# A change to a kernel

A Trainium2 kernel in Tile for eight cores. Each change is traced through the code before it is run; then its result is given, and at the end why.

## The reference

~~~python
import numpy as np
import jax
import jax.numpy as jnp
def _softmax(x, axis=-1):
    return jax.nn.softmax(x, axis=axis)
def _gelu(x):
    return jax.nn.gelu(x, approximate=True)
def _silu(x):
    return jax.nn.silu(x)
def _sigmoid(x):
    return jax.nn.sigmoid(x)
def _layernorm(x, axis=-1, eps=1e-5):
    m = jnp.mean(x, axis=axis, keepdims=True)
    v = jnp.var(x, axis=axis, keepdims=True)
    return (x - m) / jnp.sqrt(v + eps)
def _scatter_add(tgt, idx, src, axis=0):
    return tgt.at[idx].add(src)
def _segment_sum(src, seg, n):
    return jax.ops.segment_sum(src, seg, n)
kernel_name = 'mk_adj_resnorm_d4_adj_512_45ee3c'
def setup_float32(seed: int = 0):
    np.random.seed(seed)
    _w = jnp.asarray
    def _rec_inputs():
        import jax
        import jax.numpy as jnp
        _gk = jax.random.key(0)
        x = 4.136e-05 + 0.9999 * jax.random.normal(jax.random.fold_in(_gk, 1), (2708, 512), jnp.float32)
        _a = jax.random.bernoulli(jax.random.fold_in(_gk, 2), 0.00295421, (2708, 2708))
        _a = jnp.logical_or(_a, jnp.swapaxes(_a, -1, -2))
        _af = _a.astype(jnp.float32)
        adj = _af
        return x, adj
    x, adj = _rec_inputs()
    def _L0_gnn_setup():
        import jax, jax.numpy as jnp
        import numpy as np
        N = 16384
        D_IN = 512
        D_OUT = 512
        AVG_DEG = 32.0
        key = jax.random.key(0)
        k1, k2, k3, k4 = jax.random.split(key, 4)
        p = AVG_DEG / N
        adjacency = (jax.random.uniform(k1, (N, N)) < p).astype(jnp.float32)
        adjacency = jnp.maximum(adjacency, adjacency.T)
        node_degree = jnp.sum(adjacency, axis=1, keepdims=True) + 1.0
        x = jax.random.normal(k2, (N, D_IN), dtype=jnp.float32)
        W = jax.random.normal(k3, (D_IN, D_OUT), dtype=jnp.float32) * (1.0 / np.sqrt(D_IN))
        b = jax.random.normal(k4, (D_OUT,), dtype=jnp.float32) * 0.01
        return {'x': x, 'adjacency': adjacency, 'node_degree': node_degree, 'W': W, 'b': b}
    _L0_gnn_all = _L0_gnn_setup()
    _L0_gnn_in = {k: v for k, v in _L0_gnn_all.items() if k in ('W', 'b', )}
    del _L0_gnn_all
    def _L1_gnn_setup():
        import jax, jax.numpy as jnp
        import numpy as np
        EPS = 1e-08
        key = jax.random.key(0)
        k1, k2, k3, k4 = jax.random.split(key, 4)
        N, IN, OUT = (8192, 512, 512)
        x = jax.random.normal(k1, (N, IN), dtype=jnp.float32)
        adj = jax.random.uniform(k2, (N, N), dtype=jnp.float32)
        W = jax.random.normal(k3, (OUT, IN), dtype=jnp.float32) * (1.0 / np.sqrt(IN))
        b = jax.random.normal(k4, (OUT,), dtype=jnp.float32) * 0.01
        return {'x': x, 'adj': adj, 'W': W, 'b': b}
    _L1_gnn_all = _L1_gnn_setup()
    _L1_gnn_in = {k: v for k, v in _L1_gnn_all.items() if k in ('W', 'b', )}
    del _L1_gnn_all
    def _L2_gnn_setup():
        import jax, jax.numpy as jnp
        import numpy as np
        N = 8192
        D = 512
        L = 2
        NEG_SLOPE = 0.01
        def _gat_layer(x, W, adj):
            proj = x @ W
            Wh, Ws = jnp.split(proj, 2, axis=-1)
            scores = Wh @ Ws.T
            a = jax.nn.softmax(scores, axis=-1) * adj
            out = a @ Wh
            out = out + x
            return jax.nn.leaky_relu(out, NEG_SLOPE)
        key = jax.random.key(0)
        k1, k2, k3 = jax.random.split(key, 3)
        inputs = jax.random.normal(k1, (N, D), dtype=jnp.float32)
        adj = jax.random.randint(k2, (N, N), 0, 2).astype(jnp.float32)
        W_stack = jax.random.normal(k3, (L, D, 2 * D), dtype=jnp.float32) * (1.0 / np.sqrt(D))
        return {'inputs': inputs, 'adj': adj, 'W_stack': W_stack}
    _L2_gnn_all = _L2_gnn_setup()
    _L2_gnn_in = {k: v for k, v in _L2_gnn_all.items() if k in ('W_stack', )}
    del _L2_gnn_all
    def _L3_gnn_setup():
        import jax, jax.numpy as jnp
        import numpy as np
        N = 8192
        D_IN = 512
        HEADS = 8
        DPH = 512 // HEADS
        EDGE_P = 0.01
        key = jax.random.key(0)
        k1, k2, k3 = jax.random.split(key, 3)
        H = jax.random.normal(k1, (N, D_IN), dtype=jnp.float32)
        adj = (jax.random.uniform(k2, (N, N)) < EDGE_P).astype(jnp.float32)
        limit = float(np.sqrt(6.0 / (D_IN + DPH)))
        W = jax.random.uniform(k3, (HEADS, D_IN, DPH), jnp.float32, -limit, limit)
        b = jnp.zeros((HEADS, DPH), jnp.float32)
        return {'H': H, 'adj': adj, 'W': W, 'b': b}
    _L3_gnn_all = _L3_gnn_setup()
    _L3_gnn_in = {k: v for k, v in _L3_gnn_all.items() if k in ('W', 'b', )}
    del _L3_gnn_all
    return {
        "x": x,
        "adj": adj,
        "L0_gnn_W": _L0_gnn_in["W"],
        "L0_gnn_b": _L0_gnn_in["b"],
        "L1_gnn_W": _L1_gnn_in["W"],
        "L1_gnn_b": _L1_gnn_in["b"],
        "L2_gnn_W_stack": _L2_gnn_in["W_stack"],
        "L3_gnn_W": _L3_gnn_in["W"],
        "L3_gnn_b": _L3_gnn_in["b"],
    }
def reference_float32(x, adj, L0_gnn_W, L0_gnn_b, L1_gnn_W, L1_gnn_b, L2_gnn_W_stack, L3_gnn_W, L3_gnn_b):
    import jax
    import jax.numpy as jnp
    def _L0_gnn_ref(x, adjacency, node_degree, W, b):
        import jax, jax.numpy as jnp
        import numpy as np
        N = 16384
        D_IN = 512
        D_OUT = 512
        AVG_DEG = 32.0
        n = adjacency.shape[0]
        a_hat = adjacency + jnp.eye(n, dtype=adjacency.dtype)
        dinv = jax.lax.rsqrt(node_degree)
        a_norm = dinv * a_hat * dinv
        pooled = a_norm @ x + x
        return jax.nn.relu(pooled @ W + b)
    def _L1_gnn_ref(x, adj, W, b):
        import jax, jax.numpy as jnp
        import numpy as np
        EPS = 1e-08
        deg = adj.sum(axis=1)
        dis = (deg + EPS) ** (-0.5)
        a_norm = dis[:, None] * adj * dis[None, :]
        h = a_norm @ x
        return h @ W.T + b
    def _L2_gnn_ref(inputs, adj, W_stack):
        import jax, jax.numpy as jnp
        import numpy as np
        N = 8192
        D = 512
        L = 2
        NEG_SLOPE = 0.01
        def _gat_layer(x, W, adj):
            proj = x @ W
            Wh, Ws = jnp.split(proj, 2, axis=-1)
            scores = Wh @ Ws.T
            a = jax.nn.softmax(scores, axis=-1) * adj
            out = a @ Wh
            out = out + x
            return jax.nn.leaky_relu(out, NEG_SLOPE)
        x = inputs
        for l in range(W_stack.shape[0]):
            x = _gat_layer(x, W_stack[l], adj)
        return x
    def _L3_gnn_ref(H, adj, W, b):
        import jax, jax.numpy as jnp
        import numpy as np
        N = 8192
        D_IN = 512
        HEADS = 8
        DPH = 512 // HEADS
        EDGE_P = 0.01
        H_ = jnp.einsum('nd,hde->hne', H, W)
        out = jnp.einsum('nm,hme->hne', adj, H_) + b[:, None, :]
        return jnp.transpose(out, (1, 0, 2)).reshape(H.shape[0], HEADS * DPH)
    deg = jnp.maximum((adj != 0).astype(jnp.float32).sum(-1), 1.0)
    x = _layernorm(x + _L0_gnn_ref(x, adj, deg[..., None], L0_gnn_W, L0_gnn_b), axis=-1)
    x = _layernorm(x + _L1_gnn_ref(x, adj, L1_gnn_W, L1_gnn_b), axis=-1)
    x = _layernorm(x + _L2_gnn_ref(x, adj, L2_gnn_W_stack), axis=-1)
    x = _layernorm(x + _L3_gnn_ref(x, adj, L3_gnn_W, L3_gnn_b), axis=-1)
    return x
def setup_inputs():
    return {k: jnp.asarray(v).astype(jnp.bfloat16) for k, v in setup_float32(0).items()}
def reference(**inputs):
    out = reference_float32(**{k: v.astype(jnp.float32) for k, v in inputs.items()})
    return jax.tree.map(lambda v: v.astype(jnp.bfloat16), out)
~~~

## The kernel

This version passes the check below.

~~~python
from concourse import bass, mybir
from concourse.replica_groups import get_cc_xor_peer_info
BF = mybir.dt.bfloat16
F32 = mybir.dt.float32
OP = mybir.AluOpType
ACT = mybir.ActivationFunctionType
AX = mybir.AxisListType
ET = mybir.EngineType
NN = 2708
D = 512
R8 = 8
Q = 113
QP = 114
QM = 112
NS = 7
NT = 3
NO = Q * NT
NP = NO * R8
GROUPS = [list(range(8))]
NK = NS * NT
NM = QM * NT * R8
NL = NN - NM
ROWS = "R p f -> S p R f"
def input_shard_spec():
    return {}
def kernel(tc, ins, outs):
    nc = tc.nc
    x_d, a_d = ins["x"], ins["adj"]
    out = outs[0]
    pid = nc.sync.partition_id()
    start = nc.s_assert_within(pid * 336, 0, 2352, skip_runtime_bounds_check_because="a core index is at most 7")
    last2 = nc.s_assert_within(
        (pid & 3) + NM + 16, 0, NN - 1, skip_runtime_bounds_check_because="a core index is at most 7")
    with (
        tc.sbuf_pool(name="sb", bufs=1) as sb,
        tc.psum_pool(name="ps", bufs=8) as ps,
        tc.manual_schedule(engines={ET.PE, ET.Pool, ET.DVE, ET.Activation, ET.SP}),
    ):
        uid = [0]
        def nm_(p):
            uid[0] += 1
            return "%s_%d" % (p, uid[0])
        def bank(shape, dt=F32):
            return ps.tile(shape, dt, tag="b", name=nm_("bk"))
        def S(shape, dt=BF, tag=None, name="t"):
            n = nm_(name)
            return sb.tile(shape, dt, tag=tag or n, name=n)
        def blk(b, n):
            return b[:, 0:n * QP].rearrange("p (a b) -> p a b", a=n)[:, :, 0:Q]
        tails = [S([128, D]) for _ in range(4)]
        nc.vector.memset(tails[0][:], 0.0)
        anat = [S([Q, NN], tag=tg) for tg in ("p0", "p1", "bigC0")]
        xtail = S([128, D])
        nc.gpsimd.memset(xtail[:], 0.0)
        xs = [S([128, NS, D], tag="bigA%d" % t) for t in range(NT)]
        xp = x_d[0:NM, :].rearrange("(p s) f -> p (s f)", s=NK)
        def tail_row(m, t):
            return m[bass.ds(last2, 1), :] if t == 2 else m[bass.ds(pid + (NM + 8 * t), 1), :]
        def load_a(rt):
            nc.sync.dma_start(
                out=anat[rt][0:QM, :],
                in_=a_d[bass.ds(start, 336), :].rearrange("(q t) c -> t q c", t=NT)[rt])
            nc.sync.dma_start(out=anat[rt][QM:Q, :], in_=tail_row(a_d, rt))
        def load_x(eng, j, s0=0, s1=NS):
            eng.dma_start(
                out=xs[j][:, s0:s1, :].rearrange("p s f -> p (s f)"),
                in_=xp[:, (NS * j + s0) * D:(NS * j + s1) * D])
        load_x(nc.scalar, 0, 0, 2)
        load_a(0)
        load_a(1)
        load_x(nc.sync, 0, 2, NS)
        load_a(2)
        load_x(nc.sync, 1, 0, 4)
        load_x(nc.sync, 1, 4, NS)
        wsl = S([64, 2, D])
        whsl, w1sl = S([128, D]), S([64, D])
        wst = ins["L2_gnn_W_stack"][:, :, :]
        nc.sync.dma_start(out=whsl[:], in_=wst.rearrange("l f e -> (l f) e")[bass.ds(pid * 128, 128), 0:D])
        nc.sync.dma_start(out=w1sl[:], in_=ins["L1_gnn_W"][bass.ds(pid * 64, 64), :])
        nc.sync.dma_start(
            out=wsl[:], in_=wst[:, bass.ds(pid * 64, 64), D:2 * D].rearrange("l f e -> f l e"))
        load_x(nc.sync, 2)
        nc.sync.dma_start(out=xtail[:NL, :], in_=x_d[NM:NN, :])
        xown = S([Q, NT, D])
        nc.sync.dma_start(
            out=xown[0:QM, :, :], in_=x_d[bass.ds(start, 336), :].rearrange("(q t) f -> q t f", t=NT))
        for t in range(NT):
            nc.sync.dma_start(out=xown[QM:Q, t, :], in_=tail_row(x_d, t))
        w0 = S([128, 4, D])
        nc.sync.dma_start(out=w0[:], in_=ins["L0_gnn_W"][:, :].rearrange("(c p) o -> p c o", p=128))
        b0, b1, b3 = S([Q, D]), S([Q, D]), S([Q, D])
        nc.sync.dma_start(out=b0[:], in_=ins["L0_gnn_b"][:].partition_broadcast(Q))
        nc.sync.dma_start(out=b1[:], in_=ins["L1_gnn_b"][:].partition_broadcast(Q))
        wh = [S([128, 4, D]) for l in range(2)]
        w3 = S([128, 4, 8, 64])
        def late_loads():
            nc.gpsimd.memset(b3[0:1, 0:1], 0.0)
            nc.sync.dma_start(
                out=b3[:], in_=ins["L3_gnn_b"][:, :].rearrange("h e -> (h e)").partition_broadcast(Q))
            for l in range(2):
                nc.sync.dma_start(out=wh[l][:], in_=wst[l, :, 0:D].rearrange("(c p) o -> p c o", p=128))
            for h in range(8):
                nc.sync.dma_start(
                    out=w3[:, :, h, :], in_=ins["L3_gnn_W"][h, :, :].rearrange("(c p) e -> p c e", p=128))
        nc.scalar.preload_act_table_set("natural_log_exp_and_others")
        ident = S([128, 128])
        nc.gpsimd.memset(ident[:], 1.0)
        nc.gpsimd.affine_select(
            out=ident[:], in_=ident[:], compare_op=OP.is_equal, fill=0.0, base=0,
            pattern=[[-1, 128]], channel_multiplier=1,
        )
        eps = S([128, 2], F32)
        nc.gpsimd.memset(eps[:, 0:1], 1e-5)
        nc.gpsimd.memset(eps[:, 1:2], 1e-8)
        atail = S([128, NT, Q])
        nc.gpsimd.memset(atail[:], 0.0)
        ptl = S([128, NT, Q])
        nc.gpsimd.memset(ptl[:], 0.0)
        for tl in tails[1:]:
            nc.gpsimd.memset(tl[:], 0.0)
        def warm(n):
            b = bank([128, 512])
            for i in range(n):
                nc.tensor.matmul(
                    b[:], lhsT=tails[0][:, 0:128], rhs=tails[0][:], start=(i == 0), stop=(i == n - 1),
                    skip_group_check=True)
        warm(10)
        at = [S([128, NS, NT, Q]) for t in range(NT)]
        deg, degm, dinv, rsum, dis, dg = (S([Q, NT], F32) for _ in range(6))
        diag = S([Q, NT, Q])
        junks = S([Q, 4, NP], tag="gt")
        def transpose_a(rt):
            av = anat[rt][:, 0:NM].rearrange("q (p s) -> q s p", s=NK)
            for t in range(NT):
                b = bank([128, 1024], BF)
                for s in range(NS):
                    nc.tensor.transpose(
                        b[:, s * QP:s * QP + Q], av[:, NT * s + t, :], ident[:Q, :Q])
                if t == 2:
                    nc.tensor.transpose(
                        b[:NL, NS * QP:NS * QP + Q], anat[rt][:, NM:NN], ident[:Q, :Q])
                    nc.vector.tensor_copy(atail[:NL, rt, :], b[:NL, NS * QP:NS * QP + Q])
                if t == 1:
                    nc.scalar.copy(at[t][:, :, rt, :], blk(b, NS))
                else:
                    nc.vector.tensor_copy(at[t][:, :, rt, :], blk(b, NS))
        def degrees(rt):
            c = slice(rt, rt + 1)
            nc.vector.tensor_scalar(
                out=junks[:, rt, 0:NN], in0=anat[rt][:], scalar1=0.0, scalar2=None,
                op0=OP.not_equal, op1=OP.add, accum_out=deg[:, c])
            nc.vector.tensor_scalar(out=degm[:, c], in0=deg[:, c], scalar1=1.0, scalar2=None, op0=OP.max)
            nc.vector.tensor_scalar(out=dg[:, c], in0=degm[:, c], scalar1=1.0, scalar2=None, op0=OP.add)
            nc.vector.tensor_scalar(
                out=diag[:, rt, :], in0=ident[:Q, :Q], scalar1=dg[:, c], scalar2=None, op0=OP.mult)
            nc.vector.reciprocal(dinv[:, c], degm[:, c])
            nc.scalar.activation(
                out=junks[:, 3, 0:NN], in_=anat[rt][:], func=ACT.Copy, accum_out=rsum[:, c])
        def agg(acc, rt, xk, xtl, ak, atl, ts, s0=0, s1=NS, first=False, last=False, fs=range(4)):
            for t in (ts if isinstance(ts, tuple) else (ts,)):
                for s in range(s0, s1) if t < NT else (0,):
                    for f in fs:
                        fsl = slice(f * 128, (f + 1) * 128)
                        lhsT = xk[t][:, s, fsl] if t < NT else xtl[:, fsl]
                        rhs = ak[t][:, s, rt, :] if t < NT else atl[:, rt, :]
                        two = isinstance(acc, list)
                        o = acc[f // 2][:, (f % 2) * Q:(f % 2) * Q + Q] if two else acc[:, f * Q:(f + 1) * Q]
                        nc.tensor.matmul(
                            o, lhsT=lhsT, rhs=rhs,
                            start=(first and s == 0 and (f % 2 == 0 if two else f == 0)),
                            stop=(last and (f % 2 == 1 if two else f == 3)), skip_group_check=True)
        def evac(acc, rt):
            g = S([128, 4, Q], tag="aggT%d" % rt)
            nc.scalar.copy(g[:].rearrange("p a b -> p (a b)"), acc[:, 0:4 * Q])
            return g
        def agg_end(acc, rt, between, *args):
            g = S([128, 4, Q], tag="aggT%d" % rt)
            for h in range(2):
                agg(acc[h:h + 1] * 2, rt, *args, (NT - 1, NT), last=True, fs=(2 * h, 2 * h + 1))
                nc.scalar.copy(g[:, 2 * h:2 * h + 2, :].rearrange("p a b -> p (a b)"), acc[h][:, 0:2 * Q])
                if h == 0:
                    between()
            return g
        def proj(g, w, p=None):
            fresh = p is None
            p = bank([Q, 512]) if fresh else p
            for f in range(4):
                rhs = w[:, f]
                o = p[:] if len(rhs.shape) == 2 else p[:].rearrange("q (r o) -> q r o", r=R8)
                nc.tensor.matmul(
                    o, lhsT=g[:, f, :], rhs=rhs, start=(fresh and f == 0), stop=(f == 3), skip_group_check=True)
            return p
        st = S([Q, NT, 6], F32)
        mv = S([Q, NT, 2], F32)
        rs = S([Q, NT], F32)
        def ln_stats(y, rt):
            nc.vector.bn_stats(out=st[:, rt, :], in_=y)
            nc.vector.bn_aggr(out=mv[:, rt, :], in_=st[:, rt, :])
        def rstd(rt):
            nc.scalar.activation(out=rs[:, rt:rt + 1], in_=mv[:, rt, 1:2], func=ACT.Ln, bias=eps[:Q, 0:1])
            nc.scalar.activation(out=rs[:, rt:rt + 1], in_=rs[:, rt:rt + 1], func=ACT.Exp, scale=-0.5)
        def norm(o, y, rt, sc=None, eng=None):
            (eng or nc.vector).tensor_scalar(
                out=o, in0=y, scalar1=mv[:, rt, 0:1],
                scalar2=(rs[:, rt:rt + 1] if sc is None else sc),
                op0=OP.subtract, op1=OP.mult)
        def ytile(rt):
            return S([Q, D], F32, tag="y%d" % rt)
        def res(which):
            return [S([Q, D], F32, tag="%s%d" % (which, rt)) for rt in range(NT)]
        def big(which):
            return [S([128, NS, D], tag="big%s%d" % (which, t)) for t in range(NT)]
        def bigT():
            return S([128, NT, R8, 4, Q], tag="gt")
        def xrow(rt):
            return S([Q, D], tag="xr%d" % rt)
        def make_xT(xr, rt):
            b = bank([128, 1024], BF)
            for f in range(4):
                nc.tensor.transpose(b[:, f * QP:f * QP + Q], xr[:, f * 128:(f + 1) * 128], ident[:Q, :Q])
            o = S([128, 4, Q], tag="xTo%d" % rt)
            nc.scalar.copy(o[:], blk(b, 4))
            return o
        def send_rows(cc, g, tl, xr, rt, sem):
            n = cc.remote_dma_broadcast_einops(
                g[rt][:], xr[0:QM, :], remote_sem=sem, repeat="R (a s) f -> S (R a) s f", sizes=dict(a=16))
            n += cc.remote_dma_broadcast_einops(
                tl[rt * 8:(rt + 1) * 8, :], xr[QM:Q, :], remote_sem=sem, repeat="R p f -> S (R p) f")
            return n
        def share_row(cc, g, tl, xr, rt, sem):
            n = send_rows(cc, g, tl, xr, rt, sem)
            cc.wait_inc(sem, n, acquire=[g[rt][:], tl[rt * 8:(rt + 1) * 8, :]])
        def send_T(cc, gT, xT, rt, sem):
            return cc.remote_dma_broadcast_einops(
                gT[:, rt, :, :, :].rearrange("p r f q -> p r (f q)"), xT[:].rearrange("p f q -> p (f q)"),
                remote_sem=sem, repeat=ROWS)
        a0 = (xs, xtail, at, atail)
        accs = {}
        def agg0(rt, j, s0=0, s1=NS, first=False):
            for s in range(s0, s1):
                k = NS * j + s
                for f in range(4):
                    nc.tensor.matmul(
                        accs[rt][:, f * Q:(f + 1) * Q], lhsT=xs[j][:, s, f * 128:(f + 1) * 128],
                        rhs=at[k % NT][:, k // NT, rt, :], start=(first and s == 0 and f == 0), stop=False,
                        skip_group_check=True)
        def fin0(rt):
            agg(accs[rt], rt, *a0, NT)
            for f in range(4):
                nc.tensor.matmul(
                    accs[rt][:, f * Q:(f + 1) * Q], lhsT=xown[:, rt, f * 128:(f + 1) * 128],
                    rhs=diag[:, rt, :], start=False, stop=(f == 3), skip_group_check=True)
            return evac(accs[rt], rt)
        g1 = big("B")
        x1 = res("ra")
        sc1 = S([Q, NT], F32)
        mfull = S([128, 2, 4, R8, 64])
        whT = S([128, R8, D], tag="bigC1")
        w1g = S([128, R8, 256], tag="pT0")
        w1T = w1g[:].rearrange("p r (c o) -> p c r o", c=4)
        cm = tc.collective(replica_groups=GROUPS, shared_outs=[g[:] for g in g1] + [tails[0][:], mfull[:], whT[:], w1g[:]], sems=5)
        cc = cm.__enter__()
        inc = []
        ys = []
        ys = {}
        def post0(rt, p):
            y = ys[rt] = ytile(rt)
            nc.vector.scalar_tensor_tensor(
                out=y[:], in0=p[:], scalar=dinv[:, rt:rt + 1], in1=b0[:], op0=OP.mult, op1=OP.add)
            nc.vector.scalar_tensor_tensor(
                out=y[:], in0=y[:], scalar=0.0, in1=xown[:, rt, :], op0=OP.max, op1=OP.add)
            ln_stats(y[:], rt)
        def post0b(rt):
            rstd(rt)
            nc.vector.tensor_tensor(out=sc1[:, rt:rt + 1], in0=rs[:, rt:rt + 1], in1=dis[:, rt:rt + 1], op=OP.mult)
            xr = xrow(rt)
            norm(xr[:], ys[rt][:], rt, sc1[:, rt:rt + 1])
            share_row(cc, g1, tails[0], xr, rt, cc.sems[rt])
        transpose_a(0)
        transpose_a(1)
        accs[0] = bank([128, 512])
        agg0(0, 0, first=True)
        degrees(0)
        accs[1] = bank([128, 512])
        agg0(1, 0, 0, 4, first=True)
        transpose_a(2)
        degrees(1)
        degrees(2)
        nc.scalar.activation(out=dis[:], in_=rsum[:], func=ACT.Ln, bias=eps[:Q, 1:2])
        nc.scalar.activation(out=dis[:], in_=dis[:], func=ACT.Exp, scale=-0.5)
        agg0(1, 0, 4, NS)
        accs[2] = bank([128, 512])
        agg0(2, 0, first=True)
        pay, wsT = S([128, 768]), S([128, 2, 4, 64])
        b = bank([128, 1024], BF)
        for c in range(4):
            nc.tensor.transpose(b[:, 128 * c:128 * c + 128], whsl[:, 128 * c:128 * c + 128], ident[:])
        for c in range(4):
            nc.tensor.transpose(
                b[:, 512 + 64 * c:576 + 64 * c], w1sl[:, 128 * c:128 * c + 128], ident[:64, :64])
        nc.scalar.copy(pay[:], b[:, 0:768])
        b = bank([128, 1024], BF)
        for l in range(2):
            for e in range(4):
                nc.tensor.transpose(
                    b[:, (4 * l + e) * 64:(4 * l + e) * 64 + 64], wsl[:, l, e * 128:(e + 1) * 128], ident[:64, :64])
        nc.scalar.copy(wsT[:].rearrange("p l e o -> p (l e o)"), b[:, 0:512])
        incw = cc.remote_dma_broadcast_einops(whT[:], pay[:, 0:512], remote_sem=cc.sems[4], repeat=ROWS)
        incw += cc.remote_dma_broadcast_einops(w1g[:], pay[:, 512:768], remote_sem=cc.sems[4], repeat=ROWS)
        cc.wait_inc(cc.sems[4], incw, acquire=[whT[:], w1g[:]])
        agg0(0, 1)
        agg0(1, 1)
        agg0(0, 2)
        e0 = fin0(0)
        agg0(1, 2)
        post0(0, proj(e0, w0))
        e1 = fin0(1)
        post0b(0)
        agg0(2, 1, 0, 4)
        post0(1, proj(e1, w0))
        agg0(2, 1, 4, NS)
        msl = S([128, 2, 4, 64])
        agg0(2, 2)
        e2 = fin0(2)
        post0b(1)
        for l in range(2):
            b = bank([128, 512])
            for f in range(4):
                for e in range(4):
                    nc.tensor.matmul(
                        b[:, f * 64:(f + 1) * 64], lhsT=whT[:, 4 * l + f, e * 128:(e + 1) * 128], rhs=wsT[:, l, e, :],
                        start=(f == 0 and e == 0), stop=(f == 3 and e == 3), skip_group_check=True)
            nc.scalar.copy(msl[:, l, :, :].rearrange("p a b -> p (a b)"), b[:, 0:256])
        post0(2, proj(e2, w0))
        post0b(2)
        incm = cc.remote_dma_broadcast_einops(
            mfull[:].rearrange("p l f r o -> p (l f) r o"), msl[:].rearrange("p l f o -> p (l f) o"),
            remote_sem=cc.sems[3], repeat="R p b o -> S p b R o")
        cc.wait_inc(cc.sems[3], incm, acquire=[mfull[:]])
        late_loads()
        cm.__exit__(None, None, None)
        for rt in range(NT):
            norm(x1[rt][:], ys[rt][:], rt, eng=nc.gpsimd)
            nc.gpsimd.tensor_tensor(out=x1[rt][:], in0=x1[rt][:], in1=b1[:], op=OP.add)
        def conv(args, w, post, postb, mid=lambda i: None, init=lambda rt: None):
            acc = [bank([128, 512]) for _ in range(2)]
            acc.append([bank([128, 512]) for _ in range(2)])
            for rt in range(NT):
                agg(acc[rt], rt, *args, 0, first=True)
            agg(acc[0], 0, *args, 1)
            agg(acc[1], 1, *args, 1)
            agg(acc[0], 0, *args, 2)
            agg(acc[0], 0, *args, NT, last=True)
            e = evac(acc[0], 0)
            agg(acc[1], 1, *args, 2, 0, 4)
            post(0, proj(e, w, init(0)))
            agg(acc[1], 1, *args, 2, 4, NS)
            agg(acc[1], 1, *args, NT, last=True)
            e = evac(acc[1], 1)
            postb(0)
            agg(acc[2], 2, *args, 1, 0, 4)
            post(1, proj(e, w, init(1)))
            agg(acc[2], 2, *args, 1, 4, NS)
            mid(0)
            e = agg_end(acc[2], 2, lambda: postb(1), *args)
            mid(1)
            post(2, proj(e, w, init(2)))
            mid(2)
            postb(2)
        def qproj(l, xT, rt):
            q = S([128, 4, Q], tag="qT%d" % rt)
            b = bank([128, 512])
            for o in range(4):
                for f in range(4):
                    nc.tensor.matmul(
                        b[:, o * Q:(o + 1) * Q],
                        lhsT=mfull[:, l, f, 2 * o:2 * o + 2, :].rearrange("p r o -> p (r o)"), rhs=xT[:, f, :],
                        start=(f == 0 and o == 0), stop=(f == 3 and o == 3), skip_group_check=True)
            nc.scalar.copy(q[:].rearrange("p a b -> p (a b)"), b[:, 0:4 * Q])
            return q
        g2, g2T = big("C"), bigT()
        x2 = res("rb")
        xTo, qT, xrs, ys, inc, incT = {}, {}, {}, {}, [], []
        cm = tc.collective(
            replica_groups=GROUPS, shared_outs=[g[:] for g in g2] + [g2T[:]] + [tails[1][:]], sems=2 * NT)
        cc = cm.__enter__()
        def post1(rt, p):
            y = ys[rt] = ytile(rt)
            nc.vector.scalar_tensor_tensor(
                out=y[:], in0=p[:], scalar=dis[:, rt:rt + 1], in1=x1[rt][:], op0=OP.mult, op1=OP.add)
            ln_stats(y[:], rt)
        def post1b(rt):
            rstd(rt)
            xrs[rt] = xrow(rt)
            norm(xrs[rt][:], ys[rt][:], rt)
        def share_T(rt):
            xTo[rt] = make_xT(xrs[rt], rt)
            n = send_T(cc, gT_next, xTo[rt], rt, cc.sems[rt])
            cc.wait_inc(cc.sems[rt], n, acquire=[gT_next[:, rt, :, :, :]])
        gT_next = g2T
        def mid1(i):
            if i > 0:
                qT[i - 1] = qproj(0, xTo[i - 1], i - 1)
            if i < 2:
                share_T(i)
            if i == 1:
                share_row(cc, g2, tails[1], xrs[0], 0, cc.sems[NT])
        conv((g1, tails[0], at, atail), w1T, post1, post1b, mid1)
        def late1(k):
            if k == 1:
                share_T(2)
                return
            qT[2] = qproj(0, xTo[2], 2)
            for rt in range(1, NT):
                share_row(cc, g2, tails[1], xrs[rt], rt, cc.sems[NT + rt])
            cm.__exit__(None, None, None)
            for rt in range(NT):
                norm(x2[rt][:], ys[rt][:], rt, eng=nc.gpsimd)
        def gat(g, tl, gT, qT, w, p2tag, post, postb, late, mid=lambda i: None):
            pT = [S([128, NS, NT, Q], tag="pT%d" % t) for t in range(NT)]
            rinv = S([Q, NT], F32)
            nb = [S([Q, 10], F32, tag="nb%d" % rt) for rt in range(NT)]
            s6 = [S([Q, NT, 2], F32, tag="s6_%d" % rt) for rt in range(NT)]
            sw = [S([Q, NT, 2], F32, tag="sw_%d" % rt) for rt in range(NT)]
            cf = [S([Q, NT], F32, tag="cf%d" % rt) for rt in range(NT)]
            ps_ = [S([Q, NP], tag=tg) for tg in ("p0", "p1", p2tag)]
            parts = {}
            def scores(rt, t):
                bs = parts[rt, t] = []
                for h in range(2):
                    b = bank([Q, 512])
                    n = 4 - h
                    last = t == NT - 1 and h == 1
                    for f in range(4):
                        rhs = gT[:, t, :, f, 0:QM].rearrange("p r (a s) -> p s r a", a=16)[:, 4 * h:4 * h + n]
                        nc.tensor.matmul(
                            b[:, 0:128 * n].rearrange("p (s r a) -> p s r a", s=n, a=16), lhsT=qT[rt][:, f, :],
                            rhs=rhs, start=(f == 0), stop=(f == 3 and not last), skip_group_check=True)
                    if last:
                        for f in range(4):
                            nc.tensor.matmul(
                                b[:, 384:408].rearrange("p (t r) -> p t r", t=NT), lhsT=qT[rt][:, f, :],
                                rhs=gT[:, :, :, f, QM], start=False, stop=(f == 3), skip_group_check=True)
                        nc.vector.memset(b[:, 404:408], -1e30)
                    w_ = (408 if last else 384) if h else 512
                    k = 3 * t + 1 + h
                    nc.vector.tensor_reduce(
                        out=nb[rt][:, k:k + 1], in_=b[:, 0:w_], axis=AX.X, op=OP.max, negate=True)
                    bs.append((b, w_))
                lo = 3 * t if t else 1
                nm = nb[rt][:, 3 * t + 3:3 * t + 4]
                nc.vector.tensor_reduce(out=nm, in_=nb[rt][:, lo:3 * t + 3], axis=AX.X, op=OP.min)
            def exps(rt, t):
                bs = parts.pop((rt, t))
                nm = nb[rt][:, 3 * t + 3:3 * t + 4]
                if t == NT - 1:
                    nc.scalar.activation(
                        out=cf[rt][:], in_=nb[rt][:, 3:10:3], func=ACT.Exp, scale=-1.0, bias=nm)
                    for u in range(NT - 1):
                        pv = ps_[rt][:, 896 * u:896 * u + 896]
                        nc.vector.tensor_scalar(
                            out=pv, in0=pv, scalar1=cf[rt][:, u:u + 1], scalar2=None, op0=OP.mult)
                for h in range(2):
                    b, w_ = bs[h]
                    c0 = 896 * t + 512 * h
                    nc.scalar.activation(
                        out=ps_[rt][:, c0:c0 + w_], in_=b[:, 0:w_], func=ACT.Exp,
                        bias=nm, accum_out=s6[rt][:, t, h:h + 1])
            def sums(rt):
                nc.vector.tensor_tensor(
                    out=sw[rt][:], in0=s6[rt][:], in1=cf[rt][:].unsqueeze(2).to_broadcast([Q, NT, 2]), op=OP.mult)
                nc.vector.tensor_reduce(out=rinv[:, rt:rt + 1], in_=sw[rt][:], axis=AX.XY, op=OP.add)
                nc.vector.reciprocal(rinv[:, rt:rt + 1], rinv[:, rt:rt + 1])
            def ptrans(rt):
                p = ps_[rt]
                for t in range(NT):
                    b = bank([128, 1024], BF)
                    for s in range(NS):
                        nc.tensor.transpose(
                            b[:, s * QP:s * QP + Q], p[:, 896 * t + 128 * s:896 * t + 128 * s + 128], ident[:Q, :Q])
                    if t == NT - 1:
                        nc.tensor.transpose(b[:24, NS * QP:NS * QP + Q], p[:, 2688:2712], ident[:Q, :Q])
                    nc.vector.tensor_tensor(
                        out=pT[t][:, :, rt, :], in0=blk(b, NS), in1=at[t][:, :, rt, :], op=OP.mult)
                    if t == NT - 1:
                        nc.vector.tensor_tensor(
                            out=ptl[:24, rt, :], in0=b[:24, NS * QP:NS * QP + Q], in1=atail[:24, rt, :], op=OP.mult)
            args = (g, tl, pT, ptl)
            for k, (rt, t) in enumerate(((0, 0), (1, 0), (0, 1), (1, 1), (2, 0), (0, 2), (1, 2), (2, 1))):
                scores(rt, t)
                if k == 1 or k == 2:
                    late(k)
                exps(rt, t)
            ptrans(0)
            scores(2, 2)
            exps(2, 2)
            ptrans(1)
            acc = bank([128, 512])
            for t in range(NT):
                agg(acc, 0, *args, t, first=(t == 0))
            agg(acc, 0, *args, NT, last=True)
            e = evac(acc, 0)
            ptrans(2)
            for rt in range(NT):
                sums(rt)
            post(0, proj(e, w), rinv)
            acc = bank([128, 512])
            agg(acc, 1, *args, 0, first=True)
            postb(0)
            agg(acc, 1, *args, 1)
            mid(0)
            agg(acc, 1, *args, 2)
            agg(acc, 1, *args, NT, last=True)
            e = evac(acc, 1)
            acc = [bank([128, 512]) for _ in range(2)]
            agg(acc, 2, *args, 0, first=True)
            post(1, proj(e, w), rinv)
            agg(acc, 2, *args, 1)
            mid(1)
            e = agg_end(acc, 2, lambda: postb(1), *args)
            mid(2)
            post(2, proj(e, w), rinv)
            postb(2)
        g3 = big("A")
        qT2 = {}
        cm2 = [None]
        def post2(rt, p, rinv):
            y = ytile(rt)
            nc.vector.scalar_tensor_tensor(
                out=y[:], in0=p[:], scalar=rinv[:, rt:rt + 1], in1=x2[rt][:], op0=OP.mult, op1=OP.add)
            xrs[rt] = S([Q, D], tag="xz%d" % rt)
            nc.vector.scalar_tensor_tensor(
                out=xrs[rt][:], in0=y[:], scalar=0.01, in1=y[:], op0=OP.mult, op1=OP.max)
        def mid2(i):
            nonlocal cc, gT_next
            if i == 0:
                gT_next = bigT()
                cm2[0] = tc.collective(
                    replica_groups=GROUPS, shared_outs=[g[:] for g in g3] + [gT_next[:]] + [tails[2][:]], sems=2 * NT)
                cc = cm2[0].__enter__()
            if i < 2:
                share_T(i)
                share_row(cc, g3, tails[2], xrs[i], i, cc.sems[NT + i])
            if i > 0:
                qT2[i - 1] = qproj(1, xTo[i - 1], i - 1)
        gat(g2, tails[1], g2T, qT, wh[0], "bigB0", post2, lambda rt: None, late1, mid2)
        qT2[1] = qproj(1, xTo[1], 1)
        def late2(k):
            if k == 1:
                share_T(2)
                return
            share_row(cc, g3, tails[2], xrs[2], 2, cc.sems[NT + 2])
            qT2[2] = qproj(1, xTo[2], 2)
            cm2[0].__exit__(None, None, None)
        x3 = [S([Q, D], tag="ra%d" % rt) for rt in range(NT)]
        ys3 = {}
        state = {}
        z1 = dict(xrs)
        def post3(rt, p, rinv):
            y = ys3[rt] = ytile(rt)
            nc.vector.scalar_tensor_tensor(
                out=y[:], in0=p[:], scalar=rinv[:, rt:rt + 1], in1=z1[rt][:], op0=OP.mult, op1=OP.add)
            nc.vector.scalar_tensor_tensor(
                out=y[:], in0=y[:], scalar=0.01, in1=y[:], op0=OP.mult, op1=OP.max)
            nc.vector.tensor_tensor(out=y[:], in0=y[:], in1=x2[rt][:], op=OP.add)
            ln_stats(y[:], rt)
        def post3b(rt):
            if rt == 0:
                state["g4"] = big("B")
                state["cm"] = tc.collective(
                    replica_groups=GROUPS, shared_outs=[g[:] for g in state["g4"]] + [tails[3][:]], sems=NT)
                state["cc"] = state["cm"].__enter__()
            c, g4 = state["cc"], state["g4"]
            rstd(rt)
            xr = xrow(rt)
            norm(xr[:], ys3[rt][:], rt)
            share_row(c, g4, tails[3], xr, rt, c.sems[rt])
        gat(g3, tails[2], gT_next, qT2, wh[1], "bigC0", post3, post3b, late2)
        state["cm"].__exit__(None, None, None)
        for rt in range(NT):
            norm(ys3[rt][:], ys3[rt][:], rt, eng=nc.gpsimd)
            nc.gpsimd.tensor_tensor(out=x3[rt][:], in0=ys3[rt][:], in1=b3[:], op=OP.add)
        g5 = [S([Q, R8, D], tag="bigC%d" % t) for t in range(NT)]
        cm5 = tc.collective(replica_groups=GROUPS, shared_outs=[g[:] for g in g5], sems=NT)
        cc = cm5.__enter__()
        def post4(rt, p):
            y = p
            if rt < NT - 1:
                y = ytile(rt)
                nc.vector.tensor_tensor(out=y[:], in0=p[:], in1=x3[rt][:], op=OP.add)
            ys[rt] = y
            ln_stats(y[:], rt)
        def init4(rt):
            if rt < NT - 1:
                return None
            p = bank([Q, 512])
            nc.tensor.matmul(
                p[:], lhsT=ident[:Q, :Q], rhs=x3[rt][:], start=True, stop=False, skip_group_check=True)
            return p
        def post4b(rt):
            rstd(rt)
            xrs[rt] = xrow(rt)
            norm(xrs[rt][:], ys[rt][:], rt)
        conv((state["g4"], tails[3], at, atail), w3[:].rearrange("p c h e -> p c (h e)"), post4, post4b, init=init4)
        for arm in tc.SwitchCoreId([ET.Pool, ET.SP]):
            lg = arm.logical
            if lg % 8:
                to = get_cc_xor_peer_info(lg, lg % 8, node_id_4=arm.node_id_4)
                for t in range(NT):
                    cc.remote_dma(
                        g5[t][:, lg % 8, :], xrs[t][:], remote_sem=cc.sems[t], pid=to.peer_pid,
                        routing_id=to.peer_routing_id, dma_engine_mask=to.peer_dma_mask)
            else:
                n = sum(
                    bin(get_cc_xor_peer_info(lg + r, r, node_id_4=arm.node_id_4).peer_dma_mask).count("1")
                    for r in range(1, R8))
                cc.wait_entry_barrier(synchronizes=[g[:] for g in g5])
                for t in range(NT):
                    cc.wait_inc(cc.sems[t], n, acquire=[g5[t][:]])
                for t in range(NT):
                    om = out[0:NM, :].rearrange("(r q t) f -> t q r f", r=R8, t=NT)[t]
                    n = min(R8, NL - R8 * t)
                    ot = out[NM + R8 * t:NM + R8 * t + n, :].unsqueeze(0)
                    nc.sync.dma_start(out=om[:, 0, :], in_=xrs[t][0:QM, :])
                    nc.sync.dma_start(out=ot[:, 0, :], in_=xrs[t][QM:Q, :])
                    nc.sync.dma_start(out=om[:, 1:, :], in_=g5[t][0:QM, 1:, :])
                    nc.sync.dma_start(out=ot[:, 1:, :], in_=g5[t][QM:Q, 1:n, :])
        cm5.__exit__(None, None, None)
~~~

## The check

Each version is built for the chip and then run in the instruction-level simulator with its race detector on. The run must end, and the outputs must be finite and agree with the reference within bounds. A version can fail by a data race, a semaphore race, a deadlock, NaN or inf, wrong values, a read of memory that it has not written, or a refusal by the build. The simulator fills memory that was never written with NaN and refuses most reads of bytes that still belong to an earlier tile. Tile gives a tile its slot at its first write; tiles of one tag take their slots in the order in which the code first writes them, while other ready work may be reordered; a deadlock over slots is found when the kernel is built.

## Change 1, to the kernel above

~~~diff
--- before.py
+++ after.py
@@ -59,7 +59,7 @@
         def load_a(rt):
             nc.sync.dma_start(
                 out=anat[rt][0:QM, :],
-                in_=a_d[bass.ds(start, 336), :].rearrange("(q t) c -> t q c", t=NT)[rt])
+                in_=a_d[bass.ds(start, 336), :].rearrange("(a s) c -> a s c", a=16)[:, 7 * rt:7 * rt + 7, :])
             nc.sync.dma_start(out=anat[rt][QM:Q, :], in_=tail_row(a_d, rt))
         def load_x(eng, j, s0=0, s1=NS):
             eng.dma_start(
~~~

### Trace

1. The diff has one hunk, in `load_a(rt)`. The DRAM source goes from `.rearrange("(q t) c -> t q c", t=NT)[rt]` to `.rearrange("(a s) c -> a s c", a=16)[:, 7 * rt:7 * rt + 7, :]`. The destination `anat[rt][0:QM, :]` (tags p0, p1, bigC0), the tail row, semaphores, PSUM banks and sizes stay as they were.

2. Shape and bounds. 336 = 16 x 21, so `s` runs 0..20, and `7*rt:7*rt+7` takes 0..6, 7..13 and 14..20 for rt = 0, 1, 2. The source is [16, 7, 2708], 112 rows, and the destination is [112, 2708]. Element counts agree: 112 x 2708 each. Every offset stays inside the same 336-row window, so nothing is out of bounds, and all of `anat[rt][0:112]` is written when the streams are paired in order.
 Is a three-dimensional source against a two-dimensional destination refused? Other loads here flatten first, as `"p s f -> p (s f)"` in `load_x` does. That does not show a rule, and the Trainium skill does not say. Some risk of a refusal remains open.

3. Hardware legality. The SBUF side still takes its partitions from dim 0, stepping one row, with a contiguous row behind it; the DRAM side has a contiguous last dim of 5416 bytes. The DMA page of the Trainium skill derives the engine count from the slowest dims: 16 and 112 share the divisor 16. Descriptors per engine are few. No new aliasing: the same bytes of `anat[rt]` are written by the same queue. This closes.

4. Which row lands where? In order, partition q = 7a + s' of `anat[rt]` receives row start + 21a + 7rt + s'. Previously it received start + 3q + rt = start + 21a + 3s' + rt.
 - rt = 0, q = 0: new 0, old 0. Equal.
 - rt = 0, q = 1: new 1, old 3. Different.
 - rt = 1, q = 0: new 7, old 1. Different.
 - rt = 1, q = 3: new 10, old 10. Equal by chance.
 - rt = 2, q = 111 (a = 15, s' = 6): new 335, old 335. Equal.
 Equality needs 7rt + s' = 3s' + rt, that is s' = 3rt: one partition in seven. The other 96 of 112 in each tile hold another node's adjacency row.

5. Could the rest use the same new numbering? The own features load by `x_d[bass.ds(start, 336), :].rearrange("(q t) f -> q t f", t=NT)`, so `xown[q, rt]` is row start + 3q + rt. The store uses `"(r q t) f -> t q r f"`, so result q, t goes to row 336r + 3q + t. Neither changed. The `a=16` in `send_rows` looks akin: `"R (a s) f -> S (R a) s f"` puts q = 7a + s of rank R at partition 16R + a, slot s of `g[rt]`. That means node 336R + 3(7a + s) + rt = 21p + 3s + rt. It matches the columns read by `av[:, NT * s + t, :]`, where column index is 21p + 3s + t. So the column order demands the old 3q + rt rows; the gathers do not carry the new row order. The suspicion stands.

6. What the misplaced rows feed. `transpose_a(rt)` puts them into `at[t][:, :, rt, :]` and `atail`; `degrees(rt)` makes `deg`, `dinv`, `diag` and `rsum` from them, and `dis` is made from `rsum`. Layer 0 then adds `diag` times the correct `xown` row to an aggregate over another node's neighbours. Every later layer multiplies by the same `at`.
 Is the error small enough to hide? The last layer sums adj @ H_ without normalisation. Degree is near 2708 x 0.0059 = 16, and `L3_gnn_W` is uniform within sqrt(6/576) = 0.10, so H_ has spread about 0.059 x sqrt(512) = 1.3. The sum has spread about 5, against a residual of spread 1. The output is mostly the neighbour sum, so a wrong neighbour set makes a row nearly unrelated to the reference. It does not hide.

7. Finiteness. `degm` is at least 1 through `op0=OP.max`, `dis` takes Ln of rsum + 1e-8, and the LN adds 1e-5. A permutation of valid rows keeps all of these finite. NaN closes.

8. Synchronisation. No instruction is added or removed, the load still precedes its readers through the same tile, and the collectives are untouched. Races and deadlock close.

9. Weighing. The certain fault is the row order: six in seven main rows of each core pair the wrong adjacency row with node 3q + t. Only a refusal of the unequal dimensions of the DMA would come earlier, and no line establishes one. The forecast is finite but wrong outputs.

Verdict before the run: it gives wrong values (chance of passing: 2 in 100).

### Result

The version gave wrong values.

~~~text
AssertionError: relative error 1.280358e+00 > 2e-2
assert 1.2803576476439378 < 0.02
~~~

## Trying a fix

Steps 4 and 5 found this fault. The relative error 1.280358e+00 against 2e-2 compares rows 21a + 7rt + s of `a_d` with rows and columns still numbered 3q + rt. `xown`, `av`, `agg0` and the store must all take the new numbering.

~~~diff
--- before.py
+++ after.py
@@ -83,7 +83,8 @@
         nc.sync.dma_start(out=xtail[:NL, :], in_=x_d[NM:NN, :])
         xown = S([Q, NT, D])
-        nc.sync.dma_start(
-            out=xown[0:QM, :, :], in_=x_d[bass.ds(start, 336), :].rearrange("(q t) f -> q t f", t=NT))
         for t in range(NT):
+            nc.sync.dma_start(
+                out=xown[0:QM, t, :],
+                in_=x_d[bass.ds(start, 336), :].rearrange("(a s) f -> a s f", a=16)[:, 7 * t:7 * t + 7, :])
             nc.sync.dma_start(out=xown[QM:Q, t, :], in_=tail_row(x_d, t))
         w0 = S([128, 4, D])
@@ -136,5 +137,5 @@
                 for s in range(NS):
                     nc.tensor.transpose(
-                        b[:, s * QP:s * QP + Q], av[:, NT * s + t, :], ident[:Q, :Q])
+                        b[:, s * QP:s * QP + Q], av[:, NS * t + s, :], ident[:Q, :Q])
                 if t == 2:
                     nc.tensor.transpose(
@@ -239,9 +240,8 @@
         def agg0(rt, j, s0=0, s1=NS, first=False):
             for s in range(s0, s1):
-                k = NS * j + s
                 for f in range(4):
                     nc.tensor.matmul(
                         accs[rt][:, f * Q:(f + 1) * Q], lhsT=xs[j][:, s, f * 128:(f + 1) * 128],
-                        rhs=at[k % NT][:, k // NT, rt, :], start=(first and s == 0 and f == 0), stop=False,
+                        rhs=at[j][:, s, rt, :], start=(first and s == 0 and f == 0), stop=False,
                         skip_group_check=True)
         def fin0(rt):
@@ -619,10 +619,11 @@
                     cc.wait_inc(cc.sems[t], n, acquire=[g5[t][:]])
                 for t in range(NT):
-                    om = out[0:NM, :].rearrange("(r q t) f -> t q r f", r=R8, t=NT)[t]
+                    om = out[0:NM, :].rearrange("(r a s) f -> r a s f", r=R8, a=16)[:, :, 7 * t:7 * t + 7, :]
                     n = min(R8, NL - R8 * t)
                     ot = out[NM + R8 * t:NM + R8 * t + n, :].unsqueeze(0)
-                    nc.sync.dma_start(out=om[:, 0, :], in_=xrs[t][0:QM, :])
+                    nc.sync.dma_start(out=om[0], in_=xrs[t][0:QM, :])
                     nc.sync.dma_start(out=ot[:, 0, :], in_=xrs[t][QM:Q, :])
-                    nc.sync.dma_start(out=om[:, 1:, :], in_=g5[t][0:QM, 1:, :])
+                    for r in range(1, R8):
+                        nc.sync.dma_start(out=om[r], in_=g5[t][0:QM, r, :])
                     nc.sync.dma_start(out=ot[:, 1:, :], in_=g5[t][QM:Q, 1:n, :])
         cm5.__exit__(None, None, None)
~~~

Every main row q = 7a + s of tile t becomes node 336r + 21a + 7t + s, and the gathered slot s of partition p becomes 21p + 7t + s, matching `xs[t]` and `at[t]`. The tail rows keep their numbering. The new DMAs pair 16 x 7 DRAM rows with 112 partitions, as the failing version's load did when it ran. The 18 additional stores and two additional loads add no buffer. The remaining risk is a refusal of that pairing on the DRAM output side, which is small. Chance of passing: 90 in 100.

The patched version passed the check.

The run confirms that the hunks together meet the bounds; none was tested alone, and the patched version was not run on a chip. The pairing of 16 x 7 DRAM rows with 112 partitions was accepted on the output side too. The patch cures the fault and keeps the change whole. It gives up the single main-row load of `xown` and the single store per tile of ranks 1 to 7. `send_rows` and `scores` needed no edit.

## Why change 1 failed

The adjacency row in partition q of `anat[rt]` must belong to the node whose features `xown[q, rt]` holds and whose result the store writes, and the column order of `av` must match the slots that `send_rows` fills. Before the change, `"(q t) c -> t q c"`, the matching patterns of `xown` and the store, and `av[:, NT * s + t, :]` kept all of them on one numbering. No timing enters: a chip would load the same wrong rows and be harmed too (not run).

The trace in hindsight. Step 4 decided it, with the row arithmetic and the condition s' = 3rt; step 5 tied it to the unchanged `xown`, store and gather order, and both hold. The pattern of `send_rows` itself fits either numbering; the node order it yields follows from which rows `xown` and `anat` hold, so the patched version could leave it alone.

The doubt left open in step 2, whether the three-dimensional source against the two-dimensional destination is refused, is settled: the failing version built and ran as far as the comparison of values. Finiteness and synchronisation, closed in steps 7 and 8, agree with the message, which reports neither NaN nor a race. Step 6's judgement that the error would not hide is borne out.

To carry over. When a load's rearrange changes which DRAM row reaches a partition, write the row index for partition q before and after, and compare it with every unchanged load, gather and store that shares that numbering; matching shapes and bounds do not show it.
